# A change to a kernel

A Trainium2 kernel in raw Bass. Each change is traced through the code before it is run; then its result is given, and at the end why.

## The inputs

From the reference program:

~~~python
kernel_name = 'mk_metaformer_d1_conv_nchw512_r2_cfd832'
~~~

The reference program's inputs, by name, type and shape:

~~~text
x: float32 [128, 256, 9, 9]
L0_conv_alpha: float32 [1]
L0_conv_sa_key_w: float32 [256, 1, 3, 3]
L0_conv_sa_key_bn: float32 [4, 256]
L0_conv_sa_att_w1: float32 [256, 16, 1, 1]
L0_conv_sa_att_bn: float32 [4, 256]
L0_conv_sa_att_w2: float32 [32, 8, 1, 1]
L0_conv_sa_att_b2: float32 [32]
L0_conv_se_key_w: float32 [81, 1, 9]
L0_conv_se_key_b: float32 [81]
L0_conv_se_att_w1: float32 [81, 162]
L0_conv_se_att_bn: float32 [4, 81]
L0_conv_se_att_w2: float32 [9, 81]
L0_conv_se_att_b2: float32 [9]
L0_conv_se_val_w: float32 [256, 1, 3, 3]
L0_conv_se_val_b: float32 [256]
L0_ffn_Wr: float32 [8, 256]
L0_ffn_br: float32 [8]
L0_ffn_W1: float32 [8, 256, 512]
L0_ffn_b1: float32 [8, 512]
L0_ffn_W2: float32 [8, 512, 256]
L0_ffn_b2: float32 [8, 256]
~~~

## The kernel

This version passes the check below. Parts that the changes do not touch are left out, as marked.

~~~python
import concourse.bass as bass
from concourse import mybir
from contextlib import ExitStack
BS, C, H, W = 128, 256, 9, 9
HW = H * W
HALVES = C // 128
PIX = 3
PIX_TURNS = HW // PIX
D = 9
EXPERTS, HID = 8, 512
BN_EPS, LN_C_EPS, LN_T_EPS = 1e-5, 1e-6, 1e-5
G = 4
GROUPS = BS // G
PAIRS = GROUPS // 2
TOK = G * HW
SUBS = 3
ROWS = SUBS * 128
TURNS = BS * HW // ROWS
KB = HID // 128
QUAD = 4
QUADS = C // QUAD
DEPTH = 4
CHUNK = 32
AUX = 4624
TAP_ROWS = 64 + 11
PIECE = 512
PIECES = EXPERTS * 4
WSCALE = 64.0
SLOTS = 256
REGION = BS * HW + SLOTS
MOST = (2 * BS * HW + EXPERTS * (SLOTS - 1)) // SLOTS
TILES = MOST + MOST % 2
BAND0, BAND1 = 132, 160
ZLEN = 264
BAND1_START = 96
CREDIT = 2
CREDITED = """k1_c k1_ev tr_c xt_c xb_c v_c ks_c pt_c e_c x1_c fin_c gel_c cv_p mb_p tq_p st_v0 st_v1
              st_v2 st_v3 lg_p raw_p msk_c t_c band_p w2_p xft_c lgr_c rl_p sent0 sent1 sent2 yst0 yst1 yo_c
              back_p""".split()
def metaformer_kernel(nc, x, taps, tap_bn, tap_rows, toeplitz_mask, ident, band_masks, rot_masks, zstrings,
                      key_bias, se_w1, se_bn, se_w2, sa_w1, sa_bn, sa_w2, sa_b2, alpha, router, router_bias,
                      lower, before, region_start, turn, ffn_w, ffn_b1, ffn_b2, out):
    fp32, fp16, bf16 = mybir.dt.float32, mybir.dt.float16, mybir.dt.bfloat16
    ALU, ACT, AX = mybir.AluOpType, mybir.ActivationFunctionType, mybir.AxisListType
    ctx = ExitStack()
    with ctx:
        def sb(name, shape, dt=fp32):
            return ctx.enter_context(nc.sbuf_tensor(name, shape, dt))
        def sem(name):
            return ctx.enter_context(nc.semaphore(name))
        def dram(name, shape):
            return nc.dram_tensor(name, shape, fp32, kind="Internal").ap()
# ... lines 53 to 56 left out
        ident_s = sb("ident_s", [128, 128])
# ... lines 58 to 80 left out
        def take(parts, *dims):
            n = 1
            for d in dims:
                n *= d
            a = pool_[0:parts, cursor[0]:cursor[0] + n]
            cursor[0] += n
            assert cursor[0] <= C * HW
            names = "abcde"[:len(dims)]
            if len(dims) > 1:
                a = a.rearrange(f"p ({' '.join(names)}) -> p {' '.join(names)}",
                                **{m: d for m, d in zip(names, dims)})
            return a
        aux = sb("aux", [128, AUX])
        aux_at = [0]
        def take_aux(parts, *dims, dt=fp32):
            n = 1
            for d in dims:
                n *= d
            words = n if dt != fp16 else n // 2
            a = aux[0:parts, aux_at[0]:aux_at[0] + words]
            aux_at[0] += words
            assert aux_at[0] <= AUX
            a = a if dt == fp32 else a.bitcast(dt)
            names = "abcde"[:len(dims)]
            if len(dims) > 1:
                a = a.rearrange(f"p ({' '.join(names)}) -> p {' '.join(names)}",
                                **{m: d for m, d in zip(names, dims)})
            return a
# ... lines 109 to 113 left out
        ps = ctx.enter_context(nc.psum_tensor("ps", [128, 8, 512], fp32))
# ... lines 115 to 147 left out
        cursor[0] = 0
        w_s = take(128, PIECES * PIECE).bitcast(fp16).rearrange("p (s n) -> p s n", s=2)
        b2_s = take(128, EXPERTS * C)
        stage_at = cursor[0]
        rin_s = take(128, 2, 2, C)
        yo_s = take(128, 2, 2, C)
        stage_s = pool_[:, stage_at:stage_at + 3 * PIECE].rearrange("p (a n) -> p a n", a=3)
        i32, u32 = mybir.dt.int32, mybir.dt.uint32
        pos_s = sb("pos_s", [128, TURNS * 6])
        wt_s = sb("wt_s", [128, TURNS * 6])
        idx_s = sb("idx_s", [128, SUBS, 6], u32)
        base_s = sb("base_s", [128, EXPERTS])
        til_s = sb("til_s", [128, 4, EXPERTS])
        tili_s = sb("tili_s", [128, 2, EXPERTS], i32)
        tabi_s = sb("tabi_s", [1, 2, TILES], i32)
        aux_at[0] = 0
        xf_s = take_aux(128, 3, SUBS, C)
        xs_s = [take_aux(128, HALVES, ROWS) for _ in range(2)]
        xs_at = stage_at + 3 * PIECE
        xs_s.append(pool_[:, xs_at:xs_at + HALVES * ROWS].rearrange("p (h t) -> p h t", h=HALVES))
        bs_s = take_aux(128, 3, SUBS, 10)
        pr_s = take_aux(128, SUBS, 4, EXPERTS)
        cmp_s = take_aux(128, SUBS, EXPERTS, 2, EXPERTS)
        hot_s = take_aux(128, SUBS, 3, EXPERTS)
        tot_s = take_aux(128, EXPERTS)
        at_s = take_aux(128, SUBS, EXPERTS)
        pick_s = take_aux(128, 4, 3, EXPERTS)
        aux_at[0] = 3 * SUBS * C
        tab_s = take_aux(1, 4, TILES)
        tcmp_s = take_aux(1, 2, TILES, EXPERTS)
        zero_s = take_aux(128, 2, C)
        aux_at[0] = 0
        xh_s = take_aux(128, 2, 2, HALVES * SLOTS, dt=fp16)
        hf_s = take_aux(128, KB * SLOTS)
        hh_s = take_aux(128, 2, 2, KB, SLOTS, dt=fp16)
        step_s = take_aux(128, 2, TURNS * 6)
        aux_at[0] = 0
        got_s = take_aux(128, 2, 6, C)
        mix_s = take_aux(128, SUBS, C)
        names = """tapc_c settle_g settle_v settle_p var_c root_c win_out w_in x_in0 x_in1 bn_c norm xn_out
                   k1_out0 k1_outm k1_out1 u_in0 u_in1 xp_c xb_c tr_c xt_c k1_c k1_ev tab_in mask_in tab_c xq_c rk_in0
                   rk_in1 mb_p mb_e0 mb_e1 tq_p pt_c cv_p v_c ks_c r1_c st_v0 st_v1 st_v2 st_v3 ch_d ch_g kq_in0
                   kq_in1 c_in0 c_in1 v_in0 v_in1 t_c se1_p a_c lg_p lgs_c ex_c ar_c arx_c raw_p msk_c sa1_p a2_c
                   l2_p l2m_c e_c band_p x1_c phase_a wst_in0 wst_in1 wst_in2 whi_c wlo_c b2_in rm_p rw_c xs_c
                   t1_p rl_p lgr_c var2_c ln_c rstd_c nmr_c probs_c ex2_c tot_c tri_p xft_c idx_c sent0 sent1
                   sent2 scat0 scat1 scat2 ends_c base_c pad_out tab_r rin0 rin1 tt_p xhi_c xlo_c h_p gel_c hhi_c
                   hlo_c w2_p yo_c yst0 yst1 idx2_c gat0 gat1 mx0_c mix_c back_p fin_c out_s""".split()
        S = {n: sem(n) for n in names}
        def by_pixel(buf):
            return buf[:, :].rearrange("b (c p) -> b p c", p=HW)
        x1_s = big[:, :].rearrange("p (h t) -> p h t", h=HALVES)
        W_IN = 16 * 19
        block = ctx.enter_context(nc.Block())
        @block.sync
        def _(sp):
            half = C * HW // 2
            for h in range(HALVES):
                sp.dma_start(big[:, h * half:(h + 1) * half], x[:, h * half:(h + 1) * half]).then_inc(S[f"x_in{h}"], 16)
            n = 0
            for dst, src in ((ident_s[:, :], ident), (band_s[:, :], band_masks), (rot_s[:, :], rot_masks),
                             (alpha_s[:, 0:1], alpha), (se_w1_s[:, :, :], se_w1), (se_w2_s[:, :], se_w2),
                             (se_bn_s[:, :], se_bn), (sa_w1_s[:, :, :, :], sa_w1), (sa_w2_s[:, :, :], sa_w2),
# ... lines 210 to 219 left out
            def load_bands(i, par):
                sp.wait_ge(S["k1_c"], i - 1 + CREDIT)
                src = u_d[bass.ds(i * PIX, PIX), :, :].rearrange("t c j -> c t j")
                sp.dma_start(u_s[:, par], src).then_inc(S[f"u_in{par}"], 16)
# ... lines 224 to 250 left out
            sp.wait_ge(S["k1_out1"], 16 * (QUADS // DEPTH))
            def load_pair(i, first=False):
                for par in range(2):
                    g = i * 2 + par
# ... lines 255 to 262 left out
                    for dst, src, come in ((kc_s, ks_d, "c_in"), (xc_s, xn_d, "c_in"), (kr_s, k1_d, "rk_in"),
                                           (xr_s, x, "rk_in")):
                        for h in range(HALVES):
                            sp.dma_start(dst[:, par, h],
                                         src[rows, h * 128 * HW:(h + 1) * 128 * HW]
                                         .rearrange("b (c p) -> c b p", p=HW)).then_inc(S[f"{come}{par}"], 16)
            load_pair(0, first=True)
            with sp.Fori(1, PAIRS) as i:
                load_pair(i)
            sp.wait_ge(S["x1_c"], GROUPS + CREDIT)
            sp.dma_start(b2_s, bass.AP(ffn_b2.tensor, 0, [[0, 128], [1, EXPERTS * C]])).then_inc(S["b2_in"], 16)
            def load_piece(n, slot):
                if not isinstance(n, int) or n >= 3:
                    sp.wait_ge(S["wlo_c"], n - 2)
                sp.dma_start(stage_s[:, slot:slot + 1, :],
                             ffn_w[bass.ds(n, 1), :, :].rearrange("n p c -> p n c")).then_inc(S[f"wst_in{slot}"], 16)
# ... lines 279 to 283 left out
            for n in range(TURNS, PIECES):
                load_piece(n, n % 3)
            sp.wait_ge(S["ends_c"], 1)
            for e in range(EXPERTS):
                first_free = sp.value_load(tili_s[0:1, 1, e:e + 1], min_val=e * REGION,
                                           max_val=(e + 1) * REGION - SLOTS)
                sp.dma_start(rows_d[bass.ds(first_free, SLOTS), :].rearrange("(s q) c -> q s c", q=128),
                             zero_s[:, :, :]).then_inc(S["pad_out"], 16)
            sp.dma_start(rows_d[EXPERTS * REGION:, :].rearrange("(s q) c -> q s c", q=128),
                         zero_s[:, :, :]).then_inc(S["pad_out"], 16)
            sp.wait_ge(S["pad_out"], 16 * (EXPERTS + 1))
            for k in range(3):
                sp.wait_ge(S[f"scat{k}"], 96 * (TURNS // 3))
            sp.wait_ge(S["base_c"], 1)
            sp.wait_ge(S["wlo_c"], PIECES)
            def load_rows(t, par):
                row = sp.value_load(tabi_s[0:1, 0, bass.ds(t, 1)], min_val=0, max_val=EXPERTS * REGION)
                sp.dma_start(rin_s[:, par], rows_d[bass.ds(row, SLOTS), :]
                             .rearrange("(s q) c -> q s c", q=128)).then_inc(S[f"rin{par}"], 16)
            def store_rows(t, par):
                sp.dma_start(y_d[bass.ds(t * SLOTS, SLOTS), :].rearrange("(s q) c -> q s c", q=128),
                             yo_s[:, par]).then_inc(S[f"yst{par}"], 16)
            load_rows(0, 0)
            load_rows(1, 1)
            for t in range(2):
                sp.wait_ge(S["tt_p"], t + 1)
                load_rows(t + 2, t)
            with sp.Fori(1, TILES // 2 - 1) as i:
                for par in range(2):
                    t = i * 2 + par
                    sp.wait_ge(S["tt_p"], t + 1)
                    load_rows(t + 2, par)
                    sp.wait_ge(S["yo_c"], t - 1 + CREDIT)
                    store_rows(t - 2, par)
            for t in range(TILES - 4, TILES):
                sp.wait_ge(S["yo_c"], t + 1 + CREDIT)
                store_rows(t, t % 2)
            for g in range(GROUPS):
                turns = -(-(g + 1) * TOK // ROWS)
                sp.wait_ge(S["fin_c"], turns + CREDIT)
                for h in range(HALVES):
                    sp.dma_start(out[g * G:(g + 1) * G, h * 128 * HW:(h + 1) * 128 * HW]
                                 .rearrange("b (c p) -> c b p", p=HW),
                                 x1_s[:, h, g * TOK:(g + 1) * TOK]
                                 .rearrange("c (b p) -> c b p", p=HW)).then_inc(S["out_s"], 16)
            sp.wait_ge(S["out_s"], 16 * HALVES * GROUPS)
        @block.tensor
        def _(pe):
            pe.wait_ge(S["w_in"], W_IN)
            def turn_pixels(i, par):
                pe.wait_ge(S["xp_c"], i + 1)
                pe.wait_ge(S["xt_c"], i - 1 + CREDIT)
                for k in range(PIX):
                    for h in range(HALVES):
                        at = (k % 2) * C + h * 128
                        last = nc.tensor.matmul(ps[:, 2 * par + k // 2, at:at + 128], xp_s[:, par, k, h * 128:(h + 1) * 128],
                                                ident_s[:, :], start=True, stop=True)
                last.then_inc(S["tr_c"], 1)
            def convolve_pixels(i, par, come):
                pe.wait_ge(S[f"u_in{par}"], 16 * come)
                pe.wait_ge(S["xt_c"], i + 1 + CREDIT)
                pe.wait_ge(S["k1_ev"], i - 1 + CREDIT)
                for k in range(PIX):
                    b, at = 4 + 2 * par + k // 2, (k % 2) * C
                    nc.tensor.matmul(ps[:, b, at:at + 132], xt_s[:, par, k, 0:128], u_s[:, par, k, 4:136],
                                     start=True, stop=False, skip_group_check=True)
                    last = nc.tensor.matmul(ps[:, b, at + 124:at + 256], xt_s[:, par, k, 128:256],
                                            u_s[:, par, k, 0:132], start=False, stop=True, skip_group_check=True)
                last.then_inc(S["k1_c"], 1)
# ... lines 353 to 360 left out
            def turn_quad(q, par):
                pe.wait_ge(S["xq_c"], q + 1)
                pe.wait_ge(S["pt_c"], q - 1 + CREDIT)
                for c in range(QUAD):
                    last = nc.tensor.matmul(ps[0:HW, 4 + par, c * BS:(c + 1) * BS], xq_s[:, par, c, :],
                                            ident_s[:, :], start=True, stop=True)
                last.then_inc(S["tq_p"], 1)
# ... lines 368 to 403 left out
            last.then_inc(S["rm_p"], 1)
            def keys(g, par, i, first=False):
                pe.wait_ge(S[f"kq_in{par}"], 32 * (i + 1))
                if not first:
                    pe.wait_ge(S["a_c"], 2 * g)
                for n in range(2):
                    for k in range(2):
                        last = nc.tensor.matmul(ps[0:HW, n, :], se_w1_s[:, k, :],
                                                kq_s[:, par, k, 2 * n:2 * n + 2, :].rearrange("p b j -> p (b j)"),
                                                start=k == 0, stop=k == 1)
                    last.then_inc(S["se1_p"], 1)
            def spatial_1(g, par, i):
                pe.wait_ge(S[f"c_in{par}"], 64 * (i + 1))
                pe.wait_ge(S["e_c"], g + CREDIT)
                for h in range(HALVES):
                    nc.tensor.matmul(ps[:, 2 + h, 0:TOK], sa_w1_s[:, h, 0, :],
                                     kc_s[:, par, h, :, :].rearrange("p b n -> p (b n)"), start=True, stop=False)
                    nc.tensor.matmul(ps[:, 2 + h, 0:TOK], sa_w1_s[:, h, 1, :],
                                     xc_s[:, par, h, :, :].rearrange("p b n -> p (b n)"),
                                     start=False, stop=True).then_inc(S["sa1_p"], 1)
            def spatial_2(g):
                for h in range(HALVES):
                    pe.wait_ge(S["a2_c"], g * 2 + h + 1)
                    nc.tensor.matmul(ps[:, 2 + h, 0:TOK], sa_w2_s[:, h, :], a2_s[:, h, :],
                                     start=True, stop=True).then_inc(S["l2_p"], 1)
            def tap_logits(g, par):
                pe.wait_ge(S["a_c"], 2 * g + 2)
                pe.wait_ge(S["a2_c"], 2 * g + 1)
                for j in range(G * 2):
                    last = nc.tensor.matmul(ps[:, 2, TOK + j * D:TOK + (j + 1) * D],
                                            a_s[:, par, j // 2, (j % 2) * 128:(j % 2 + 1) * 128],
                                            se_w2_s[:, :], start=True, stop=True)
                last.then_inc(S["lg_p"], 1)
            def unmasked(g, par, i):
                pe.wait_ge(S["arx_c"], i)
                for n in range(2):
                    pe.wait_ge(S["msk_c"], 2 * g - 1 + n + CREDIT)
                    for b in range(2):
                        for h in range(HALVES):
                            last = nc.tensor.transpose(ps[:, 5 - n, b * C + h * 128:b * C + (h + 1) * 128],
                                                       arx_s[:, par * 8 + (2 * n + b) * 2 + h, :], ident_s[:, :])
                    last.then_inc(S["raw_p"], 1)
            def band(g, par, i):
# ... lines 447 to 460 left out
                last.then_inc(S["band_p"], 1)
            def pe_turn(i, first=False, front=True, back=True, late=True):
                if front:
                    keys(2 * i, 0, i, first)
# ... lines 465 to 489 left out
            def token_rows(r, slot):
                pe.wait_ge(S["xs_c"], r + 1)
                if not isinstance(r, int) or r > 2:
                    pe.wait_ge(S["xft_c"], r - 2 + CREDIT)
                for s in range(SUBS):
                    for h in range(HALVES):
                        last = nc.tensor.transpose(
                            ps[:, 2 * slot + s // 2, (s % 2) * C + h * 128:(s % 2) * C + (h + 1) * 128],
                            xs_s[slot][:, h, s * 128:(s + 1) * 128], ident_s[:, :])
                last.then_inc(S["t1_p"], 1)
            def token_logits(r, slot):
                pe.wait_ge(S["lgr_c"], r + CREDIT)
                for s in range(SUBS):
                    for h in range(HALVES):
                        last = nc.tensor.matmul(ps[:, 6, s * EXPERTS:(s + 1) * EXPERTS],
                                                xs_s[slot][:, h, s * 128:(s + 1) * 128], router_s[:, h, :],
                                                start=h == 0, stop=h == 1)
                last.then_inc(S["rl_p"], 1)
            def places(r):
                pe.wait_ge(S["tot_c"], r + 1)
                nc.tensor.matmul(ps[:, 7, 0:EXPERTS], before_s[:, :], tot_s[:, :], start=True, stop=True)
                nc.tensor.matmul(ps[:, 7, EXPERTS:2 * EXPERTS], ones_s[:, :], tot_s[:, :],
                                 start=True, stop=True).then_inc(S["tri_p"], 1)
            token_rows(0, 0)
            token_rows(1, 1)
            token_logits(0, 0)
            with pe.Fori(0, TURNS // 3 - 1) as i:
                for k in range(3):
                    token_rows(i * 3 + k + 2, (k + 2) % 3)
                    token_logits(i * 3 + k + 1, (k + 1) % 3)
                    places(i * 3 + k)
            for r in range(TURNS - 3, TURNS):
                if r + 2 < TURNS:
                    token_rows(r + 2, (r + 2) % 3)
                if r + 1 < TURNS:
                    token_logits(r + 1, (r + 1) % 3)
                places(r)
            def turn_rows(t, par, come, first=False):
                pe.wait_ge(S[f"rin{par}"], 16 * come)
                if not first:
                    pe.wait_ge(S["xlo_c"], t - 1)
                for h in range(HALVES):
                    for s in range(2):
                        last = nc.tensor.transpose(ps[:, par, h * SLOTS + s * 128:h * SLOTS + (s + 1) * 128],
                                                   rin_s[:, par, s, h * 128:(h + 1) * 128], ident_s[:, :])
                last.then_inc(S["tt_p"], 1)
            def up(t, par, first=False):
                e = pe.value_load(tabi_s[0:1, 1, bass.ds(t, 1)], min_val=0, max_val=EXPERTS - 1)
                pe.wait_ge(S["xlo_c"], t + 1)
                if not first:
                    pe.wait_ge(S["gel_c"], 4 * (t - 1) + CREDIT)
                pe.sem_inc(S["settle_p"], 1)
                for j in range(KB):
                    o = ps[:, 2 + 2 * par + j // 2, (j % 2) * SLOTS:(j % 2 + 1) * SLOTS]
                    n = 0
                    for k in range(HALVES):
                        for a, b in ((0, 0), (0, 1), (1, 0)):
                            last = nc.tensor.matmul(o, w_s[:, a, bass.ds(e * (4 * PIECE) + (k * HID + j * 128), 128)],
                                                    xh_s[:, par, b, k * SLOTS:(k + 1) * SLOTS],
                                                    start=n == 0, stop=n == 5)
                            n += 1
                    last.then_inc(S["h_p"], 1)
            def down(t, par):
                e = pe.value_load(tabi_s[0:1, 1, bass.ds(t, 1)], min_val=0, max_val=EXPERTS - 1)
                pe.wait_ge(S["hlo_c"], t + 1)
                pe.wait_ge(S["yo_c"], t - 1 + CREDIT)
                for s in range(2):
                    n = 0
                    for j in range(KB):
                        for a, b in ((0, 0), (0, 1), (1, 0)):
                            last = nc.tensor.matmul(ps[:, 6 + par, s * C:(s + 1) * C],
                                                    hh_s[:, par, a, j, s * 128:(s + 1) * 128],
                                                    w_s[:, b, bass.ds(e * (4 * PIECE) + (2 * PIECE + j * C), C)],
                                                    start=n == 0, stop=n == 11)
                            n += 1
                last.then_inc(S["w2_p"], 1)
            pe.wait_ge(S["tab_r"], 1)
            pe.wait_ge(S["wlo_c"], PIECES)
            turn_rows(0, 0, 1, first=True)
            turn_rows(1, 1, 1, first=True)
            up(0, 0, first=True)
            with pe.Fori(0, TILES // 2 - 1) as i:
                for k in range(2):
                    t = i * 2 + 1 + k
                    turn_rows(t + 1, k, i + 2)
                    up(t, 1 - k)
                    down(t - 1, k)
            up(TILES - 1, 1)
            down(TILES - 2, 0)
            down(TILES - 1, 1)
            with pe.Fori(0, TURNS) as g:
                pe.wait_ge(S["mix_c"], g + 1)
                pe.wait_ge(S["fin_c"], g + CREDIT)
                for h in range(HALVES):
                    for s in range(SUBS):
                        last = nc.tensor.transpose(ps[:, h, s * 128:(s + 1) * 128], mix_s[:, s, h * 128:(h + 1) * 128],
                                                   ident_s[0:128, 0:128])
                last.then_inc(S["back_p"], 1)
        @block.vector
        def _(dve):
            done = {"before": 0, "links": 0, "roots": 0}
            def start(ins):
                done["links"] += 1
                ins.then_inc(S["ch_d"], 1)
            def settled():
                dve.wait_ge(S["ch_d"], done["before"] + done["links"])
            def link(ins):
                start(ins)
                settled()
            def inverse_root(var, eps, scale, dst):
                nc.vector.tensor_scalar(dst, var, scale, eps, ALU.mult, ALU.add).then_inc(S["var_c"], 1)
                done["roots"] += 1
                dve.wait_ge(S["root_c"], done["roots"])
                link(nc.vector.reciprocal(dst, dst))
            early, unroll = 60, 15
            def pixel_statistics(first, pixels, run, chans, part):
                with dve.Fori(0, pixels // run) as i:
                    for k in range(run):
                        at = bass.ds(i * run + (first + k), 1)
                        ins = nc.vector.bn_stats(bn_s[:, at, part:part + 2, :].rearrange("p n e s -> p (n e s)"),
                                                 by_pixel(big)[:, at, chans].rearrange("p n c -> p (n c)"))
                    ins.then_inc(S["bn_c"], 1)
# ... lines 612 to 632 left out
            def xn_back(i, par):
                dve.wait_ge(S["xp_c"], i + 1)
                dve.sem_inc(S["settle_v"], 1)
                nc.vector.tensor_copy(by_pixel(big)[:, bass.ds(i * PIX, PIX), :], xp_s[:, par]).then_inc(S["xb_c"], 1)
            def k1_out(i, par):
                dve.wait_ge(S["k1_c"], i + 1 + CREDIT)
                for k in range(0, PIX, 2):
                    n = min(2, PIX - k)
                    ins = nc.vector.tensor_tensor(by_pixel(pool_)[:, bass.ds(i * PIX + k, n), :],
                                                  ps[:, 4 + 2 * par + k // 2, 0:n * C].rearrange("p (k c) -> p k c", k=n),
                                                  kb_s[:, bass.ds(i * PIX + k, n)].unsqueeze(2).to_broadcast([128, n, C]),
                                                  ALU.add)
                ins.then_inc(S["k1_ev"], 1)
# ... lines 646 to 718 left out
            def mask_bands(g):
                for n in range(2):
                    dve.wait_ge(S["raw_p"], g * 2 + n + 1 + CREDIT)
                    raw = ps[:, 5 - n, :].rearrange("p (b c) -> p b c", b=2)
                    nc.vector.tensor_tensor(a0_s[:, 2 * n:2 * n + 2, :], raw[:, :, 0:BAND0],
                                            band_s[:, 0:BAND0].unsqueeze(1).to_broadcast([128, 2, BAND0]), ALU.mult)
                    nc.vector.tensor_tensor(a1_s[:, 2 * n:2 * n + 2, :], raw[:, :, BAND1_START:C],
                                            band_s[:, BAND0:].unsqueeze(1).to_broadcast([128, 2, BAND1]),
                                            ALU.mult).then_inc(S["msk_c"], 1)
            def x1_rows(g):
                return x1_s[:, :, bass.ds(g * TOK, TOK)]
            def without_band(g, par):
                dve.wait_ge(S["e_c"], g + 1 + CREDIT)
                sm, e3 = sm_s[:, par], e_s[:, par].rearrange("p h b n -> p (h b) n")
                nc.vector.reciprocal(sm[:, 0, :], sm[:, 3, :])
                link(nc.vector.tensor_tensor(e3, e3, xc_s[:, par].rearrange("p h b n -> p (h b) n"), ALU.mult))
                link(nc.vector.tensor_tensor(e3, e3, sm[:, 0, :].unsqueeze(2).to_broadcast([128, HALVES * G, HW]),
                                             ALU.mult))
                link(nc.vector.tensor_tensor(e3, e3, kc_s[:, par].rearrange("p h b n -> p (h b) n"), ALU.add))
                dve.wait_ge(S["r1_c"], g + 1)
                nc.vector.scalar_tensor_tensor(x1_rows(g), e_s[:, par].rearrange("p h b n -> p h (b n)"),
                                               alpha_s[:, 1:2], kr_s[:, par].rearrange("p h b n -> p h (b n)"),
                                               ALU.mult, ALU.add).then_inc(S["t_c"], 1)
            def add_band(g):
                dve.wait_ge(S["band_p"], g + 1 + CREDIT)
                dve.wait_ge(S["t_c"], g + 1 + CREDIT)
                rows = x1_rows(g)
                nc.vector.tensor_tensor(rows, rows, ps[:, 6:8, 0:TOK], ALU.add).then_inc(S["x1_c"], 1)
            wide = [128, G * 4, D]
            def tap_maximum(i):
                link(nc.vector.reduce_max(st_s[:, 0, :], lg_s, axis=AX.X))
                nc.vector.tensor_tensor(lg_s, lg_s, st_s[:, 0, :].unsqueeze(2).to_broadcast(wide),
                                        ALU.subtract).then_inc(S["lgs_c"], 1)
# ... lines 752 to 804 left out
            def low_piece(n, slot):
                dve.wait_ge(S["whi_c"], n + 1)
                cols = bass.ds(n * PIECE, PIECE)
                nc.vector.scalar_tensor_tensor(w_s[:, 1, cols], stage_s[:, slot], WSCALE, w_s[:, 0, cols],
                                               ALU.mult, ALU.subtract).then_inc(S["wlo_c"], 1)
            def row_part(slot, s):
                return nc.vector.bn_stats(bs_s[:, slot, s, 0:6],
                                          ps[:, 2 * slot + s // 2, (s % 2) * C:(s % 2 + 1) * C])
            def row_total(slot):
                bs = bs_s[:, slot]
                dve.sem_inc(S["settle_v"], 1)
                for s in range(SUBS):
                    ins = nc.vector.bn_aggr(bs[:, s, 6:8], bs[:, s, 0:6])
                link(ins)
                nc.vector.tensor_scalar(bs[:, :, 8:9], bs[:, :, 7:8], LN_T_EPS, None, ALU.add).then_inc(S["var2_c"], 1)
            def row_offset(r, slot):
                bs = bs_s[:, slot]
                dve.wait_ge(S["rstd_c"], r + 1)
                nc.vector.scalar_tensor_tensor(bs[:, :, 9:10], bs[:, :, 6:7], -1.0, bs[:, :, 8:9],
                                               ALU.mult, ALU.mult).then_inc(S["nmr_c"], 1)
# ... lines 825 to 909 left out
            nc.vector.memset(zero_s[:, :, :], 0.0)
            nc.vector.tensor_copy(tili_s[:, 1, :], base_s[:, :]).then_inc(S["ends_c"], 1)
            for n in range(TURNS, PIECES):
                low_piece(n, n % 3)
# ... lines 914 to 931 left out
            link(nc.vector.reduce_sum(tab_s[:, 1, :], tcmp_s[:, 1], axis=AX.X))
            nc.vector.tensor_scalar(tab_s[:, 2, :], tab_s[:, 0, :], float(EXPERTS), float(SLOTS), ALU.is_lt, ALU.mult)
            link(nc.vector.tensor_tensor(tab_s[:, 1, :], turn_s[:, :], tab_s[:, 1, :], ALU.subtract))
            link(nc.vector.tensor_tensor(tab_s[:, 1, :], tab_s[:, 1, :], tab_s[:, 2, :], ALU.mult))
            link(nc.vector.scalar_tensor_tensor(tab_s[:, 2, :], tab_s[:, 0, :], float(REGION), tab_s[:, 1, :],
                                                ALU.mult, ALU.add))
            link(nc.vector.tensor_scalar(tab_s[:, 3, :], tab_s[:, 0, :], float(EXPERTS - 1), None, ALU.min))
            link(nc.vector.tensor_copy(tabi_s[:, 0, :], tab_s[:, 2, :]))
            nc.vector.tensor_copy(tabi_s[:, 1, :], tab_s[:, 3, :]).then_inc(S["base_c"], 1)
            for k in range(3):
                dve.wait_ge(S[f"scat{k}"], 96 * (TURNS // 3))
            dve.wait_ge(S["pad_out"], 16 * (EXPERTS + 1))
            dve.wait_ge(S["b2_in"], 16)
            dve.sem_inc(S["tab_r"], 1)
            def split_rows(t, par):
                dve.wait_ge(S["xhi_c"], t + 1)
                nc.vector.tensor_tensor(xh_s[:, par, 1, :], ps[:, par, :], xh_s[:, par, 0, :],
                                        ALU.subtract).then_inc(S["xlo_c"], 1)
            def split_hidden(t, par):
                dve.wait_ge(S["gel_c"], 4 * (t + 1) + CREDIT)
                hi, lo = (hh_s[:, par, k].rearrange("p j n -> p (j n)") for k in range(2))
                nc.vector.tensor_copy(hi, hf_s).then_inc(S["hhi_c"], 1)
                dve.wait_ge(S["hhi_c"], t + 1)
                nc.vector.tensor_tensor(lo, hf_s, hi, ALU.subtract).then_inc(S["hlo_c"], 1)
            def scaled_rows(t, par, k):
                e = dve.value_load(tabi_s[0:1, 1, bass.ds(t, 1)], min_val=0, max_val=EXPERTS - 1)
                dve.wait_ge(S["w2_p"], t + 1 + CREDIT)
                dve.wait_ge(S[f"yst{par}"], 16 * k + CREDIT)
                nc.vector.scalar_tensor_tensor(yo_s[:, par], ps[:, 6 + par, :].rearrange("p (s c) -> p s c", s=2),
                                               1.0 / WSCALE, b2_s[:, bass.ds(e * C, C)].unsqueeze(1)
                                               .to_broadcast([128, 2, C]), ALU.mult, ALU.add).then_inc(S["yo_c"], 1)
            split_rows(0, 0)
            split_rows(1, 1)
            pos, new, other = pos_s[:, :], step_s[:, 0, :], step_s[:, 1, :]
            link(nc.vector.tensor_scalar(new, pos, delta[:, 0:1], None, ALU.add))
            for e in range(1, EXPERTS):
                link(nc.vector.tensor_scalar(other, pos, float(e * REGION), cnt[:, e:e + 1], ALU.is_ge, ALU.mult))
                link(nc.vector.tensor_tensor(new, new, other, ALU.add))
            link(nc.vector.tensor_copy(pos, new))
            with dve.Fori(0, TILES // 2 - 1) as i:
                for k in range(2):
                    t = i * 2 + 1 + k
                    split_hidden(t - 1, k)
                    dve.wait_ge(S["h_p"], 4 * t)
                    split_rows(t + 1, k)
                    scaled_rows(t - 1, k, i)
            for t in range(TILES - 2, TILES):
                split_hidden(t, t % 2)
                scaled_rows(t, t % 2, t // 2)
            def ask(g, par):
                dve.sem_inc(S["settle_v"], 1)
                nc.vector.tensor_copy(idx_s[:, par, :], pos_s[:, bass.ds(g * 6, 6)]).then_inc(S["idx2_c"], 1)
            def combine(g, par, come):
                dve.wait_ge(S[f"gat{par}"], 96 * come)
                dve.wait_ge(S["back_p"], g + CREDIT)
                dve.sem_inc(S["settle_v"], 1)
                w0, w1 = (wt_s[:, bass.ds(g * 6 + 3 * k, 3)].unsqueeze(2).to_broadcast([128, SUBS, C]) for k in range(2))
                nc.vector.tensor_tensor(mix_s[:, :, :], got_s[:, par, 0:3, :], w0, ALU.mult).then_inc(S["mx0_c"], 1)
                nc.vector.tensor_tensor(got_s[:, par, 3:6, :], got_s[:, par, 3:6, :], w1, ALU.mult).then_inc(S["mx0_c"], 1)
                dve.wait_ge(S["mx0_c"], 2 * g + 2)
                nc.vector.tensor_tensor(mix_s[:, :, :], mix_s[:, :, :], got_s[:, par, 3:6, :],
                                        ALU.add).then_inc(S["mix_c"], 1)
                dve.wait_ge(S["mix_c"], g + 1)
            def finish(g):
                x1 = x1_s[:, :, bass.ds(g * ROWS, ROWS)]
                dve.wait_ge(S["back_p"], g + 1 + CREDIT)
                nc.vector.tensor_tensor(x1, x1, ps[:, 0:2, 0:ROWS], ALU.add).then_inc(S["fin_c"], 1)
# ... lines 999 to 1011 left out
        def _(act):
            act.wait_ge(S["var_c"], 1)
            nc.scalar.activation(stats[:, 1, :], stats[:, 1, :], ACT.Sqrt).then_inc(S["root_c"], 1)
            def normalise(i, par):
                act.wait_ge(S["tr_c"], i - 1 + CREDIT)
                act.wait_ge(S["xb_c"], i - 1 + CREDIT)
                for k in range(PIX):
                    at = bass.ds(i * PIX + k, 1)
                    ins = nc.scalar.activation(xp_s[:, par, k:k + 1, :], by_pixel(big)[:, at, :], ACT.Identity,
                                               bias=stats[:, 2, at], scale=stats[:, 1, at])
                ins.then_inc(S["xp_c"], 1)
            def transposed(i, par):
                act.wait_ge(S["tr_c"], i + 1 + CREDIT)
                act.wait_ge(S["k1_c"], i - 1 + CREDIT)
                nc.scalar.activation(xt_s[:, par].rearrange("p k c -> p (k c)"),
                                     ps[:, 2 * par:2 * par + 2, :].rearrange("p b n -> p (b n)")[:, 0:PIX * C],
                                     ACT.Copy).then_inc(S["xt_c"], 1)
            act.wait_ge(S["norm"], 1)
            normalise(0, 0)
# ... lines 1031 to 1045 left out
            with act.Fori(0, C // CHUNK) as i:
                for n in range(0, 9, 2):
# ... lines 1048 to 1051 left out
                    nc.scalar.activation(m_s[:, :, :, n * 9:(n + 1) * 9].rearrange("p c v m -> p m v c"),
                                         flat.rearrange("p (m v c) -> p m v c", m=9, v=2), ACT.Copy).then_inc(S["mb_e0"], 1)
                for k in range(CHUNK // QUAD):
                    q, par = i * (CHUNK // QUAD) + k, k % DEPTH
# ... lines 1056 to 1059 left out
                    nc.scalar.activation(v_s[:, par].rearrange("p (k c) n -> p k c n", k=2), cv[:, :, :, 0, :],
                                         ACT.Copy).then_inc(S["v_c"], 1)
                    nc.scalar.activation(ks_s[:, par].rearrange("p (k c) n -> p k c n", k=2), cv[:, :, :, 1, :],
                                         ACT.Relu).then_inc(S["ks_c"], 1)
            act.wait_ge(S["phase_a"], 1)
            def residues(i):
                act.wait_ge(S["ar_c"], i + 1)
                act.wait_ge(S["raw_p"], 4 * i + CREDIT)
                nc.scalar.activation(arx_s.rearrange("p j (t n) -> p j t n", n=16),
                                     ar_s.unsqueeze(2).to_broadcast([128, G * 4, 8, 16]),
                                     ACT.Copy).then_inc(S["arx_c"], 1)
            def attentions(i, first=False):
                for par in range(2):
                    g = i * 2 + par
# ... lines 1074 to 1101 left out
            def tokens(r, slot):
                if not isinstance(r, int) or r > 2:
                    act.wait_ge(S["rl_p"], r - 2 + CREDIT)
                nc.scalar.activation(xs_s[slot], x1_s[:, :, bass.ds(r * ROWS, ROWS)], ACT.Copy).then_inc(S["xs_c"], 1)
            def deviations(r, slot):
                v = bs_s[:, slot, :, 8:9]
                act.wait_ge(S["var2_c"], r + 1)
                nc.scalar.activation(v, v, ACT.Ln).then_inc(S["ln_c"], 1)
                act.wait_ge(S["ln_c"], r + 1)
                nc.scalar.activation(v, v, ACT.Exp, scale=-0.5).then_inc(S["rstd_c"], 1)
            def rows(r, i, slot):
                act.wait_ge(S["nmr_c"], r + 1)
                act.wait_ge(S[f"sent{slot}"], i + CREDIT)
                for s in range(SUBS):
                    ins = nc.scalar.activation(xf_s[:, slot, s, :], ps[:, 2 * slot + s // 2, (s % 2) * C:(s % 2 + 1) * C],
                                               ACT.Identity, bias=bs_s[:, slot, s, 9:10], scale=bs_s[:, slot, s, 8:9])
                ins.then_inc(S["xft_c"], 1)
            def high_piece(n, slot, come):
                act.wait_ge(S[f"wst_in{slot}"], 16 * come)
                nc.scalar.activation(w_s[:, 0, bass.ds(n * PIECE, PIECE)], stage_s[:, slot], ACT.Copy,
                                     scale=WSCALE).then_inc(S["whi_c"], 1)
            def act_turn(r, i, slot, ahead=2):
                if ahead > 1:
                    tokens(r + 2, (slot + 2) % 3)
                high_piece(r, slot, i + 1)
                act.wait_ge(S["probs_c"], r + 1)
                nc.scalar.activation(pr_s[:, :, 2, :], pr_s[:, :, 1, :], ACT.Exp).then_inc(S["ex2_c"], 1)
                if ahead:
                    deviations(r + 1, (slot + 1) % 3)
                    rows(r + 1, i + (slot + 1) // 3, (slot + 1) % 3)
            tokens(0, 0)
            tokens(1, 1)
            deviations(0, 0)
            rows(0, 0, 0)
            with act.Fori(0, TURNS // 3 - 1) as i:
                for k in range(3):
                    act_turn(i * 3 + k, i, k)
            for r in range(TURNS - 3, TURNS):
                act_turn(r, r // 3, r % 3, ahead=TURNS - 1 - r)
            for n in range(TURNS, PIECES):
                high_piece(n, n % 3, n // 3 + 1)
            act.wait_ge(S["tab_r"], 1)
            def high_rows(t, par, first=False):
                act.wait_ge(S["tt_p"], t + 1)
                if not first:
                    act.wait_ge(S["h_p"], 4 * (t - 1))
                nc.scalar.activation(xh_s[:, par, 0, :], ps[:, par, :], ACT.Copy).then_inc(S["xhi_c"], 1)
            def gelu(t, par, first=False):
                e = act.value_load(tabi_s[0:1, 1, bass.ds(t, 1)], min_val=0, max_val=EXPERTS - 1)
                if not first:
                    act.wait_ge(S["hlo_c"], t)
                for j in range(KB):
                    act.wait_ge(S["h_p"], 4 * t + j // 2 * 2 + 2)
                    nc.scalar.activation(hf_s[:, j * SLOTS:(j + 1) * SLOTS],
                                         ps[:, 2 + 2 * par + j // 2, (j % 2) * SLOTS:(j % 2 + 1) * SLOTS], ACT.Gelu,
                                         bias=b1_s[:, bass.ds(e * KB + j, 1)], scale=1.0 / WSCALE).then_inc(S["gel_c"], 1)
            high_rows(0, 0, first=True)
            high_rows(1, 1, first=True)
            gelu(0, 0, first=True)
            with act.Fori(0, TILES // 2 - 1) as i:
                for k in range(2):
                    t = i * 2 + 1 + k
                    high_rows(t + 1, k)
                    gelu(t, 1 - k)
            gelu(TILES - 1, 1)
        @block.gpsimd
        def _(pool):
            for n in CREDITED:
                pool.sem_inc(S[n], CREDIT)
            pool.wait_ge(S["w_in"], W_IN)
            def settle():
                pool.sem_inc(S["settle_g"], 1)
            pool.wait_ge(S["tab_c"], 1)
            with pool.Fori(0, QUADS // 2) as i:
                for par in range(2):
                    q = i * 2 + par
# ... lines 1178 to 1181 left out
            pool.wait_ge(S["phase_a"], 1)
            with pool.Fori(0, PAIRS) as i:
                for par in range(2):
                    g = i * 2 + par
# ... lines 1186 to 1196 left out
            def scatter(r, i, slot, relay=True):
                pool.wait_ge(S["xft_c"], r + 1 + CREDIT)
                pool.wait_ge(S["idx_c"], r + 1)
                settle()
                for k in range(6):
                    nc.gpsimd.indirect_dma_start(
                        out=rows_d[:, :], out_offset=bass.IndirectOffsetOnAxis(ap=idx_s[:, slot, k:k + 1], axis=0),
                        in_=xf_s[:, slot, k % 3, :], in_offset=None).then_inc(S[f"scat{slot}"], 16)
                if relay:
                    before, come = (slot + 2) % 3, (i + 1 if slot else i)
                    pool.wait_ge(S[f"scat{before}"], 96 * come)
                    pool.sem_inc(S[f"sent{before}"], 1)
            for r in range(3):
# ... lines 1210 to 1213 left out
            for par in range(2):
                pool.wait_ge(S[f"yst{par}"], 16 * (TILES // 2) + CREDIT)
            pool.wait_ge(S["w2_p"], TILES + CREDIT)
            def gather(r, par):
                pool.wait_ge(S["idx2_c"], r + 1)
                settle()
                for k in range(6):
                    nc.gpsimd.indirect_dma_start(
                        out=got_s[:, par, k, :], out_offset=None, in_=y_d[:, :],
                        in_offset=bass.IndirectOffsetOnAxis(ap=idx_s[:, par, k:k + 1], axis=0))\
                      .then_inc(S[f"gat{par}"], 16)
# ... lines 1225 to 1228 left out
def _shape_constants(np):
# ... lines 1230 to 1251 left out
    before = (r[:, None] < r[None]).astype(np.float32)
    region = np.tile(np.arange(EXPERTS, dtype=np.float32) * REGION, (128, 1))
    tiles = np.arange(TILES, dtype=np.float32)[None]
    lower = np.tile(np.tril(np.ones((EXPERTS, EXPERTS)), -1).reshape(1, -1), (128, 1))
    f = np.float32
    return toep, np.concatenate([band0, band1], 1).astype(f), rot.astype(f), rows, lower.astype(f), before, region, tiles
def kernel(**inputs):
# ... lines 1259 to 1263 left out
    toep, bands, rot, rows, lower, before, region, tiles = _shape_constants(np)
# ... lines 1265 to 1284 left out
    def halves(a):
        return np.ascontiguousarray(a.reshape(HALVES, 128, -1).transpose(1, 0, 2))
# ... lines 1287 to 1305 left out
    for name, a in arrays.items():
        a = np.ascontiguousarray(a)
        feeds[f"in_{name}"] = a
        args.append(nc.dram_tensor(f"in_{name}", a.shape, mb.dt.from_np(a.dtype), kind="ExternalInput").ap())
    args.append(nc.dram_tensor("out_0", (BS, C * HW), mb.dt.float32, kind="ExternalOutput").ap())
# ... lines 1311 to 1314 left out
~~~

## The check

Each version is built for the chip and then run in the instruction-level simulator with its race detector on. The run must end, and the outputs must be finite and agree with the reference within bounds. A version can fail by a data race, a semaphore race, a deadlock, NaN or inf, wrong values, a read of memory that it has not written, or a refusal by the build. The simulator fills memory that was never written with NaN and refuses most reads of bytes that still belong to an earlier tile. The race detector takes semaphore waits and drains, with what follows from them, as order. Queue order serves between TensorE's matmuls and transposes, except in the row-tile case below; on another engine it does not order a compute instruction's write after an earlier compute instruction's read, whatever the distance. It also counts as data races, when nothing orders them, two engines on one PSUM bank and 32-partition quadrant, reads included; two matmuls from different row tiles of one tiling mode into one bank and quadrant; and two Pool instructions in which different Q7 cores both read or both write the same 16 partitions, the cores being counted from each operand's start partition. A wait on an engine's compute instruction covers its earlier compute instructions. Most reads of SBUF or PSUM bytes last written under another tensor's name are refused, padding included.

## Change 1, to the kernel above

~~~diff
--- before.py
+++ after.py
@@ -160,6 +160,7 @@
         til_s = sb("til_s", [128, 4, EXPERTS])
         tili_s = sb("tili_s", [128, 2, EXPERTS], i32)
         tabi_s = sb("tabi_s", [1, 2, TILES], i32)
+        xr_pair = sb("xr_pair", [128, 2, 2, 2 * C], fp16)
         aux_at[0] = 0
         xf_s = take_aux(128, 3, SUBS, C)
         xs_s = [take_aux(128, HALVES, ROWS) for _ in range(2)]
@@ -190,7 +191,7 @@
                    kq_in1 c_in0 c_in1 v_in0 v_in1 t_c se1_p a_c lg_p lgs_c ex_c ar_c arx_c raw_p msk_c sa1_p a2_c
                    l2_p l2m_c e_c band_p x1_c phase_a wst_in0 wst_in1 wst_in2 whi_c wlo_c b2_in rm_p rw_c xs_c
                    t1_p rl_p lgr_c var2_c ln_c rstd_c nmr_c probs_c ex2_c tot_c tri_p xft_c idx_c sent0 sent1
-                   sent2 scat0 scat1 scat2 ends_c base_c pad_out tab_r rin0 rin1 tt_p xhi_c xlo_c h_p gel_c hhi_c
+                   sent2 scat0 scat1 scat2 ends_c base_c pad_out tab_r rin0 rin1 xb_in0 xb_in1 settle_s xhi_c xlo_c h_p gel_c hhi_c
                    hlo_c w2_p yo_c yst0 yst1 idx2_c gat0 gat1 mx0_c mix_c back_p fin_c out_s""".split()
         S = {n: sem(n) for n in names}
         def by_pixel(buf):
@@ -303,19 +304,39 @@
             def store_rows(t, par):
                 sp.dma_start(y_d[bass.ds(t * SLOTS, SLOTS), :].rearrange("(s q) c -> q s c", q=128),
                              yo_s[:, par]).then_inc(S[f"yst{par}"], 16)
-            load_rows(0, 0)
-            load_rows(1, 1)
+            def turn_rows(t, par):
+                sp.wait_ge(S["xlo_c"], t + 1)
+                sp.sem_inc(S["settle_s"], 1)
+                if not isinstance(t, int) or t >= 2:
+                    sp.wait_ge(S["h_p"], 4 * (t - 1))
+                sp.sem_inc(S["settle_s"], 1)
+                for s in range(2):
+                    sp.dma_start_transpose(
+                        xh_s[:, par].rearrange("p a (h t) -> p (a h) t", h=HALVES)[:, :, s * 128:(s + 1) * 128],
+                        xr_pair[:, par, s, :]).then_inc(S[f"xb_in{par}"], 16)
             for t in range(2):
-                sp.wait_ge(S["tt_p"], t + 1)
+                load_rows(t, t)
+            for t in range(2):
+                turn_rows(t, t)
                 load_rows(t + 2, t)
-            with sp.Fori(1, TILES // 2 - 1) as i:
+            for t in range(2, 4):
+                turn_rows(t, t % 2)
+                load_rows(t + 2, t % 2)
+                if t == 3:
+                    sp.wait_ge(S["yo_c"], 1 + CREDIT)
+                    store_rows(0, 0)
+            with sp.Fori(2, TILES // 2 - 1) as i:
                 for par in range(2):
                     t = i * 2 + par
-                    sp.wait_ge(S["tt_p"], t + 1)
+                    turn_rows(t, par)
                     load_rows(t + 2, par)
-                    sp.wait_ge(S["yo_c"], t - 1 + CREDIT)
-                    store_rows(t - 2, par)
-            for t in range(TILES - 4, TILES):
+                    sp.wait_ge(S["yo_c"], t - 2 + CREDIT)
+                    store_rows(t - 3, 1 - par)
+            for t in range(TILES - 2, TILES):
+                turn_rows(t, t % 2)
+                sp.wait_ge(S["yo_c"], t - 2 + CREDIT)
+                store_rows(t - 3, 1 - t % 2)
+            for t in range(TILES - 3, TILES):
                 sp.wait_ge(S["yo_c"], t + 1 + CREDIT)
                 store_rows(t, t % 2)
             for g in range(GROUPS):
@@ -524,18 +545,9 @@
                 if r + 1 < TURNS:
                     token_logits(r + 1, (r + 1) % 3)
                 places(r)
-            def turn_rows(t, par, come, first=False):
-                pe.wait_ge(S[f"rin{par}"], 16 * come)
-                if not first:
-                    pe.wait_ge(S["xlo_c"], t - 1)
-                for h in range(HALVES):
-                    for s in range(2):
-                        last = nc.tensor.transpose(ps[:, par, h * SLOTS + s * 128:h * SLOTS + (s + 1) * 128],
-                                                   rin_s[:, par, s, h * 128:(h + 1) * 128], ident_s[:, :])
-                last.then_inc(S["tt_p"], 1)
-            def up(t, par, first=False):
+            def up(t, par, come, first=False):
                 e = pe.value_load(tabi_s[0:1, 1, bass.ds(t, 1)], min_val=0, max_val=EXPERTS - 1)
-                pe.wait_ge(S["xlo_c"], t + 1)
+                pe.wait_ge(S[f"xb_in{par}"], 32 * come)
                 if not first:
                     pe.wait_ge(S["gel_c"], 4 * (t - 1) + CREDIT)
                 pe.sem_inc(S["settle_p"], 1)
@@ -565,16 +577,13 @@
                 last.then_inc(S["w2_p"], 1)
             pe.wait_ge(S["tab_r"], 1)
             pe.wait_ge(S["wlo_c"], PIECES)
-            turn_rows(0, 0, 1, first=True)
-            turn_rows(1, 1, 1, first=True)
-            up(0, 0, first=True)
+            up(0, 0, 1, first=True)
             with pe.Fori(0, TILES // 2 - 1) as i:
                 for k in range(2):
                     t = i * 2 + 1 + k
-                    turn_rows(t + 1, k, i + 2)
-                    up(t, 1 - k)
+                    up(t, 1 - k, i + 1 + k)
                     down(t - 1, k)
-            up(TILES - 1, 1)
+            up(TILES - 1, 1, TILES // 2)
             down(TILES - 2, 0)
             down(TILES - 1, 1)
             with pe.Fori(0, TURNS) as g:
@@ -945,7 +954,7 @@
             dve.sem_inc(S["tab_r"], 1)
             def split_rows(t, par):
                 dve.wait_ge(S["xhi_c"], t + 1)
-                nc.vector.tensor_tensor(xh_s[:, par, 1, :], ps[:, par, :], xh_s[:, par, 0, :],
+                nc.vector.tensor_tensor(xr_pair[:, par, :, C:2 * C], rin_s[:, par], xr_pair[:, par, :, 0:C],
                                         ALU.subtract).then_inc(S["xlo_c"], 1)
             def split_hidden(t, par):
                 dve.wait_ge(S["gel_c"], 4 * (t + 1) + CREDIT)
@@ -971,9 +980,8 @@
             with dve.Fori(0, TILES // 2 - 1) as i:
                 for k in range(2):
                     t = i * 2 + 1 + k
+                    split_rows(t + 1, k)
                     split_hidden(t - 1, k)
-                    dve.wait_ge(S["h_p"], 4 * t)
-                    split_rows(t + 1, k)
                     scaled_rows(t - 1, k, i)
             for t in range(TILES - 2, TILES):
                 split_hidden(t, t % 2)
@@ -1141,11 +1149,11 @@
             for n in range(TURNS, PIECES):
                 high_piece(n, n % 3, n // 3 + 1)
             act.wait_ge(S["tab_r"], 1)
-            def high_rows(t, par, first=False):
-                act.wait_ge(S["tt_p"], t + 1)
-                if not first:
-                    act.wait_ge(S["h_p"], 4 * (t - 1))
-                nc.scalar.activation(xh_s[:, par, 0, :], ps[:, par, :], ACT.Copy).then_inc(S["xhi_c"], 1)
+            def high_rows(t, par, come):
+                act.wait_ge(S[f"rin{par}"], 16 * come)
+                if not isinstance(come, int) or come > 1:
+                    act.wait_ge(S[f"xb_in{par}"], 32 * (come - 1))
+                nc.scalar.activation(xr_pair[:, par, :, 0:C], rin_s[:, par], ACT.Copy).then_inc(S["xhi_c"], 1)
             def gelu(t, par, first=False):
                 e = act.value_load(tabi_s[0:1, 1, bass.ds(t, 1)], min_val=0, max_val=EXPERTS - 1)
                 if not first:
@@ -1155,13 +1163,13 @@
                     nc.scalar.activation(hf_s[:, j * SLOTS:(j + 1) * SLOTS],
                                          ps[:, 2 + 2 * par + j // 2, (j % 2) * SLOTS:(j % 2 + 1) * SLOTS], ACT.Gelu,
                                          bias=b1_s[:, bass.ds(e * KB + j, 1)], scale=1.0 / WSCALE).then_inc(S["gel_c"], 1)
-            high_rows(0, 0, first=True)
-            high_rows(1, 1, first=True)
+            high_rows(0, 0, 1)
+            high_rows(1, 1, 1)
             gelu(0, 0, first=True)
             with act.Fori(0, TILES // 2 - 1) as i:
                 for k in range(2):
                     t = i * 2 + 1 + k
-                    high_rows(t + 1, k)
+                    high_rows(t + 1, k, i + 2)
                     gelu(t, 1 - k)
             gelu(TILES - 1, 1)
         @block.gpsimd
~~~

### Trace

1. The hunks, in order.
- `xr_pair` is a new fp16 tensor [128, 2, 2, 512], 4096 bytes per partition.
- Semaphore `tt_p` goes; `xb_in0`, `xb_in1` and `settle_s` come.
- SP gains `turn_rows`: two DMA transposes per tile from `xr_pair` into `xh_s`. Loads and stores are rescheduled, with stores lagging by three tiles.
- PE loses `turn_rows` (banks 0 and 1); `up` waits on `xb_in`.
- DVE `split_rows` reads `rin_s` and the high half and writes the low half of `xr_pair`. It moves ahead of `split_hidden` and loses its `h_p` wait.
- ACT `high_rows` reads `rin_s` and writes the high half, waiting on `rin` and `xb_in`.

2. Allocation. The `names` list holds 122 semaphores, now 124. The total of SBUF bytes cannot be formed, since lines 58 to 80 are left out; growth is 4 KiB. `tt_p` has no remaining printed use.

3. Are the operands legal? ACT and DVE read fp32 SBUF and write fp16 SBUF, both over [128, 2, 256]: `rin_s[:, par]` against `xr_pair[:, par, :, 0:C]`. The Trainium skill's DMA page asks for an HWDGE issuer, a 2-byte dtype, an SBUF destination, a partition count that is a multiple of 16 and 32-byte alignment. SP issues, fp16 is used, there are 128 partitions, and column offsets are multiples of 256 bytes. The base of `xr_pair` depends on the allocator, which is not printed, so no fault rests on it.

4. Does the transpose land in the right layout? The input row is 512 columns, c = a·256 + h·128 + p. The output view is `"p a (h t) -> p (a h) t"`: a steps 512 and h steps 256, so they merge into a dimension of 4 at step 256. The slice `s*128:(s+1)*128` gives [128, 4, 128]. With chunk j = 2a + h, `xh_s[p, par, a, h*256 + s*128 + q]` receives column c of row q. `up` reads `xh_s[:, par, b, k*SLOTS:(k+1)*SLOTS]`, b being high or low, k the half. The old PE transpose put the same element at `h * SLOTS + s * 128`. The values agree: high is the fp16 cast and low is fp32 minus high, cast to fp16.

5. `rin_s` reuse. `load_rows(t + 2)` follows `sp.wait_ge(S["xlo_c"], t + 1)`. The DVE read of tile t carries that increment, and DVE first waited `xhi_c` for t+1, so the ACT read is covered too. The first loads overwrite the stage buffer after `sp.wait_ge(S["wlo_c"], PIECES)`, unchanged. ACT come values: tile 2 waits `rin0` for 32; in the last trip i=42 tile 87 waits `rin1` for 16·44. The counts match 44 loads per parity.

6. `xr_pair` reuse. `high_rows(t)` waits `xb_in{par}` for 32·(come−1). For tile 2 that is 32, both transposes of tile 0. DVE writes the low half only after `xhi_c`, which follows that wait, so both halves are protected. The DVE read of the old high half precedes `xlo_c`, which precedes the transposes. Both halves and both s are written before the first transpose reads them.

7. Can the wrong increments meet an `xb_in` wait? Tile t+2's transposes need `h_p` 4(t+1), which needs `up(t)`, which itself waited 32·come. They also need `xlo_c` t+3, hence ACT's own wait passed. So no later DMA is in flight while a wait for 32·come is open, and it needs both full 16s. The skill's warning on two DMAs sharing a semaphore is met, because the wait asks for both. PE trips: i=0, k=0 is tile 1, come 1; k=1 is tile 2, come 2; i=42 gives tiles 85 and 86, come 43 and 44; tile 87 uses 44. All agree with tile//2 + 1.

8. `xh_s` reuse. The transpose of tile t waits `h_p` 4·(t−1), the end of `up(t-2)`. Tile 2 waits 4; tile 87 waits 344. For tiles 0 and 1 the bytes are aux words 0 to 1023, formerly `xf_s`, read by the scatters. SP waited `scat{k}` for 96·9 before loading, which closes it. Later `got_s` overlays this after `w2_p` reaches `TILES + CREDIT`, behind every `up`.

9. Does the removed DVE wait on `h_p` 4·t leave anything bare? It guarded the old DVE write of `xh_s`, now gone. `split_hidden(t-1)` rewrites `hh_s` last read by `down(t-3)`; DVE had already waited `w2_p` in `scaled_rows(t-3)`. The removed PE wait on `xlo_c` guarded banks 0 and 1, which this phase no longer uses. `up(0)` writes banks 2 and 3 after `tab_r`, whose signaller waited on the scatters and thus on ACT's bank reads through `xft_c`. The closing phase writes bank 0 only after `mix_c`, which is further downstream.

10. Store counts. TILES: (20736 + 2040)//256 = 88. Store 0 is unrolled at t=3. The Fori runs i=2..42, t=4..85, storing 1..82 with parity `1 - par`, matching t−3. Then 83 and 84, then 85 to 87: all 88. Loads reach t+2 = 87. Waits `t - 2 + CREDIT` mean tile t−3 has been produced.

11. Is there a cycle? `scaled_rows(2)` needs store 0, issued after `turn_rows(3)`: `xlo_c` 4 and `h_p` 8. DVE did `split_rows(3)` before, and `up(1)` needs only `xb_in1` at 32 on top of the waits already met. In general `scaled_rows(n)` needs store n−2, issued in SP step n+1, which needs `split_rows(n+1)`, earlier in DVE order, and `up(n-1)`, earlier than `down(n)`. ACT's `high_rows(n+2)` follows `gelu(n)`, which needs `hlo_c` n from `split_hidden(n-1)`, earlier. Its load follows `turn_rows(n)`. SP step n waits at its end for tile n−3's output, already made. At the tail `scaled_rows(87)` needs store 85, after step 87 and tile 85's output. No cycle.

12. Concurrent transposes. The skill's warning concerns two streams; all transposes here are issued from SP, so they are one stream. Pool only gathers later, without transpose, and no remote writes appear.

13. Weighing. Every reused buffer is closed by a wait, counts run out exactly, and no cycle appears. The riskiest new access is the transpose into `xh_s`, closed by `sp.wait_ge(S["h_p"], 4 * (t - 1))` and by the PE's `xb_in` wait. The residue is a build refusal over the three-dimensional transpose output, base alignment or space, which no printed line establishes. The forecast is a pass.

Verdict before the run: it passes the check (chance of passing: 75 in 100).

### Result

The version failed with a data race.

~~~text
RaceCondition: Single-core race (core 0)
READ(tabi_s) without proper synchronization with prior op WRITE(tabi_s) which is DVE instruction #2234, but this READ is only synchronized with DVE instructions through #2233.
Prior Instruction I-4450 : DVE TensorCopy wait:S[ch_d]>=915 out=[dt.int32@tabi_s_set+88:[[176, 1], [1, 88]]] in=[dt.float32@aux_set+2568:[[4624, 1], [1, 88]]]  update:S[base_c]++1
Current Instruction I-1600 :  PE TensorLoad wait:S[wlo_c]>=32 out=[R[PE_tmp_load_tabi_s_1599]] in=[dt.int32@tabi_s_set+88:[[176, 1], [1, 1]]] 
~~~

## Trying a fix

The race is on `tabi_s`. DVE #2234 copies `tab_s[:, 3, :]` into `tabi_s[:, 1, :]` and carries `base_c`. The PE load in `up(0, 0, 1, first=True)` is ordered only through DVE #2233. Its preceding waits are `tab_r` and `wlo_c`; `dve.sem_inc(S["tab_r"], 1)` carries no completion of the copy, and DVE itself waited only `ch_d` 915 before it. Formerly PE's `turn_rows` waited `rin0` first, and SP had waited `base_c` before loading. The change deleted those calls and left that order in `xb_in0`, which `up` awaits after its `value_load`. PE must see `base_c` before the first load. One wait beside `tab_r` serves every `up` and `down`. ACT waits `rin0` and DVE waits `xhi_c` before their own loads, so they need nothing.

~~~diff
--- before.py
+++ after.py
@@ -577,4 +577,5 @@
                 last.then_inc(S["w2_p"], 1)
             pe.wait_ge(S["tab_r"], 1)
+            pe.wait_ge(S["base_c"], 1)
             pe.wait_ge(S["wlo_c"], PIECES)
             up(0, 0, 1, first=True)
~~~

The increment of `base_c` is attached to DVE #2234, so the new wait orders every later PE load of `tabi_s` after the copy. It counts the only increment of that semaphore, and DVE reaches the copy without needing the PE phase behind the wait, so no cycle arises. The first race may have hidden a fault in the transposes, their layout or the shared `xb_in` counts. Their waits trace cleanly, so a pass is more likely. Chance of passing: 80 in 100.

The patched version passed the check.

The pass confirms that `pe.wait_ge(S["base_c"], 1)` cures the fault; the patched version was not run on a chip. It gives up no part of the change and adds little: `up(0)` waits `xb_in0` anyway, which SP reaches only after its own `base_c` wait. Moving the `value_load` in `up` below that `xb_in` wait is another place to mend, untested here. The run tested no hunk of the change alone.

## Why change 1 failed

An increment on an engine instruction orders that instruction and the earlier ones of its engine; of its engine's compute instructions, a bare `sem_inc` orders only what the engine has already waited for or drained. `base_c` rides on the copy itself; `dve.sem_inc(S["tab_r"], 1)` rides on no engine instruction, and the DVE waits between the two, on `scat`, `pad_out` and `b2_in`, do not cover the copy. Before the change, the `rin0` wait in PE's `turn_rows` passed on SP's `sp.wait_ge(S["base_c"], 1)`.

A chip could be harmed (not run there): the Trainium skill's PSUM page says an increment on a sequencer-only instruction can fire while the engine's work is in flight, and names semaphore ops in that class. `up(0)` could then take a stale expert index.

The trace in hindsight. Step 9 went wrong. It lists as the removed PE wait only the one on `xlo_c`. The deleted block also held `pe.wait_ge(S[f"rin{par}"], 16 * come)`, which was never examined for what it carried besides `rin_s`. Step 9 then used `tab_r` as order for the bank reads. That holds for those, since DVE had waited on the scatters first, but the step did not ask whether `tab_r` covers the `tabi_s` copy printed above it.

Step 7 examined the `xb_in` wait in `up` but not the `value_load` that stands before it. Step 13 ranked the `xh_s` transpose as riskiest; the message does not name it, and the patched version passed with it untouched. Its claim that only a build refusal was left as a risk was false, since the race on `tabi_s` was open. The counts in steps 2, 5, 7 and 10 hold on recounting.

To carry over. When a deleted block held a wait, trace everything that wait carried, including tables read by later `value_load`s on that engine. A bare `sem_inc` after an engine instruction does not replace it unless its engine first waited for that instruction to complete or made an explicit drain. Ahead of the read, look for a wait, direct or through another engine, on the increment of the producer or of a later compute instruction of its engine.
